# A change to a kernel

A Trainium2 kernel in raw Bass. Each change is traced through the code before it is run; then its result is given, and at the end why.

## The inputs

The reference program's inputs, by name, type and shape:

~~~text
x: float32 [3125, 128]
src: int32 [50000]
dst: int32 [50000]
edge_weight: float32 [50000]
L0_gnn_W: float32 [128, 128]
L0_gnn_a: float32 [256, 1]
L1_gnn_W: float32 [3, 128, 128]
L1_gnn_b: float32 [3, 128]
L2_gnn_W: float32 [5, 256, 256]
L2_gnn_w_ih: float32 [768, 256]
L2_gnn_w_hh: float32 [768, 256]
L2_gnn_b_ih: float32 [768]
L2_gnn_b_hh: float32 [768]
L2_gnn_l0_w: float32 [256, 384]
L2_gnn_l0_b: float32 [256]
L2_gnn_l1_w: float32 [128, 256]
L2_gnn_l1_b: float32 [128]
L3_gnn_W1: float32 [128, 128]
L3_gnn_b1: float32 [128]
L3_gnn_W2: float32 [128, 128]
L3_gnn_b2: float32 [128]
~~~

## The kernel

This version passes the check below. Parts that the changes do not touch are left out, as marked.

~~~python
import concourse.bass as bass
from concourse import mybir
from concourse.alu_op_type import AluOpType as ALU
from contextlib import ExitStack
N, D, E = 3125, 128, 50000
P = 125
T = N // P
CH = 500
NQ = CH // P
NC = N // CH
SC = NC + 1
LANE = 128
ROWS = (4, 4, 4, 4, 3, 3, 3)
FIRST = (0, 4, 8, 12, 16, 19, 22)
CHUNK = [c for c in range(SC) for _ in range(ROWS[c])]
ET = -(-E // LANE)
EG = 4
WIN = 512 // T
NW = -(-N // WIN)
WC = WIN * T
WH = -(-NW // LANE)
ROUND = 1.5 * 2.0 ** 23
S2 = 256
GL, CL = 5, 3
# ... lines 25 to 34 left out
TILES = NBATCH * BATCH
DIGIT = 56
ZF = 39
ZN = 490
ZW = 4 * ZN
TABLE = ZF * LANE * ZW
DUMP = N * N + 8192
FAR = 1000.0
# ... lines 43 to 48 stand in the diff
X = mybir.AxisListType.X
def gnn_kernel(nc, x, src, dst, ew, aW, aA, cW, cB, gW, wih, whh, bih, bhh, l0w, l0b, l1w, l1b,
               w1, b1, w2, b2, out):
    ctx = ExitStack()
    def dram(name, shape, dt=f32):
        return nc.dram_tensor(name, shape, dt).ap()
    WT = dram("WT", (TABLE, 1))
    sD = dram("sD", (1, N))
    digD = dram("digD", (EG * LANE, 8, LANE), f16)
    nearD = dram("nearD", (EG * LANE * LANE, 1))
    scatD = dram("scatD", (LANE, 2, TILES), i32)
# ... lines 60 to 64 left out
    xhD = dram("xhD", (P, T, D))
    hnD = dram("hnD", (P, T, 2, S2), f16)
    hTD = dram("hTD", (128, 2, N))
    xhTD = dram("xhTD", (128, N))
    x1D = dram("x1D", (P, T, D))
    xh1D = dram("xh1D", (P, T, D))
    x2D = dram("x2D", (P, T, D))
    with ctx:
        def sem(name):
            return ctx.enter_context(nc.semaphore(name))
        banks = ctx.enter_context(nc.psum_tensor("banks", [128, 8, 512], f32))
        PS = [banks[:, i, :] for i in range(8)]
        big = ctx.enter_context(nc.sbuf_tensor("big", [128, T * N // 2 + 1], f32))
        A = big[:].bitcast(f16)[0:P, 0:T * N].rearrange("p (t n) -> p t n", n=N)
        def kept(name, shape, dt=f32):
            return ctx.enter_context(nc.sbuf_tensor(name, shape, dt))
        col = kept("cols", [P, 4, T])
        ident = kept("ident", [128, 128])
        identh = kept("identh", [128, 128], f16)
# ... lines 84 to 89 stand in the diff
                return c.enter_context(nc.sbuf_tensor(name, shape, dt))
            ecol = room[:, 1, 0:4 * EG * LANE].rearrange("p (i e) -> p i e", i=4)
            edges = dict(
                ecol=ecol,
                comb=ecol[:, 0],
                sib=ecol[:, 1],
                keyc=ecol[:, 2],
                wc=ecol[:, 3],
                wp=room[:, 1, 4 * EG * LANE:6 * EG * LANE].bitcast(bf16).rearrange("p (e i) -> p e i", i=4),
                rank=sb("rank", [128, 1], i32),
                wcol=sb("wcol", [128, 2, SB * LANE]),
                visits=sb("visits", [1, 4, 160], i32),
                pairs=sb("pairs", [128, WC], f16),
                nodes=sb("nodes", [128, P], f16),
                first=sb("first", [128, NW]),
                place=sb("place", [128, EG * LANE]),
                past=sb("past", [128, NW]),
                dump=sb("dump", [128, 1]),
                rows=sb("rows", [8, RD, BATCH, 2, LANE], f16),
                scol=col[:, 0, :],
                trow=trow,
                ident=ident,
                identh=identh)
# ... lines 113 to 122 stand in the diff
    used = [0]
    def sb(name, shape, dt=f32):
        size, at = 1, used[0]
        for n in shape[1:]:
            size *= n
        used[0] += -(-size // (2 if dt == f16 else 1))
        assert used[0] <= T * N // 2, name
        v = big[0:shape[0], at:used[0]]
        if dt != f32:
            v = v.bitcast(dt)
        dims = " ".join(f"d{i}" for i in range(1, len(shape)))
        kw = {f"d{i}": shape[i] for i in range(2, len(shape))}
        return v[:, 0:size].rearrange(f"p ({dims}) -> p {dims}", **kw) if len(shape) > 2 else v[:, 0:size]
    return sb
def root(V_, done, y, v, tmp):
    done(V_.tensor_scalar(y.bitcast(i32), v.bitcast(i32), -0.5, float(0x5F3759DF), ALU.mult, ALU.add))
    for _ in range(3):
# ... lines 140 to 142 left out
def prepare(nc, sem, PS, big, edges, x, src, dst, ew, aW, aA, gW, wih, whh, l0w, l1w, w1, w2,
            digD, nearD, VD, whhD, l0D, l1D, w12D, xhD):
    with ExitStack() as c:
        sb = pieces(big)
        (ecol, wcol, wp, rank, visits, scol, trow, ident, identh, pairs, nodes, first, place, past, dump) = (edges[n] for n in (
            "ecol", "wcol", "wp", "rank", "visits", "scol", "trow", "ident", "identh", "pairs", "nodes", "first", "place", "past", "dump"))
# ... lines 149 to 157 left out
        over = sb("over", [128, 3, EG, NW])
# ... lines 159 to 164 left out
        part = sb("part", [128, EG, LANE])
# ... lines 166 to 173 left out
        low = sb("low", [128, WH])
# ... lines 175 to 206 left out
        loaded, a_in, w_in, g_in, rest_in, eloaded, ew_in, padded, made, chain = (
            sem(s) for s in ("loaded", "a_in", "w_in", "g_in", "rest_in", "eloaded", "ew_in", "padded", "made", "chain"))
        edge_t, edge_c, w_t, w_c, v_t, v_c, v_st = (
            sem(s) for s in ("edge_t", "edge_c", "w_t", "w_c", "v_t", "v_c", "v_st"))
        x_in, u_t, u_c, red_r, outs, cs_out, gathered, found, row_t, row_c, gath_t, gath_c, h_r, ht_t, ht_c, tr_t, tr_c = (
            sem(s) for s in ("x_in", "u_t", "u_c", "red_r", "outs", "cs_out", "gathered", "found", "row_t", "row_c", "gath_t", "gath_c",
                             "h_r", "ht_t", "ht_c", "tr_t", "tr_c"))
        dve_did = sem("dve_did")
        EDGES, CS, ABC, CAND, UPPER, TILES_, ROWS, REP, SCALED, DIGITS, LESS = range(1, 12)
        MADE, ALL = 7, 17
        def runs(nat, rows, cols, tr, per=4):
# ... lines 218 to 243 left out
        with nc.Block() as block:
            @block.gpsimd
            def _(pool):
# ... lines 247 to 252 left out
                g.memset(ident[:], 0.0).then_inc(made, 1)
                g.memset(identh[:], 0.0).then_inc(made, 1)
# ... lines 255 to 288 left out
            def _(sp):
# ... lines 290 to 303 left out
                for d_, s_ in ((whhD, whhT), (l0D, l0T), (l1D, l1T), (w12D, w12T)):
                    sp.dma_start(d_, s_[:].rearrange("p a b -> p (a b)")).then_inc(outs, 16)
# ... lines 306 to 308 left out
                for ch in range(SC):
                    tiles = slice(ch * NQ, min(T, (ch + 1) * NQ))
                    sp.wait_ge(h_r, ch + 1)
                    sp.dma_start(xhD[:, tiles, :], h[:, tiles, :]).then_inc(outs, 16)
                sp.wait_ge(outs, 16 * (7 + SC))
            @block.tensor
            def _(pe):
# ... lines 316 to 330 left out
                def feature_row(ch):
# ... lines 332 to 337 left out
                    nc.tensor.matmul(PS[(0, 5)[ch % 2]][0:P + 1, 0:w], ub[:], hT[:, ch * CH:ch * CH + w], start=True, stop=True).then_inc(tr_t, 1)
                pe.wait_ge(made, MADE)
                pe.wait_ge(loaded, 16)
# ... lines 341 to 399 left out
            def _(act):
                loads(act, src, ei[:, 0], eloaded)
                act.dma_start(aWN[:, 0, :], aW).then_inc(loaded, 16)
# ... lines 403 to 422 left out
                def affine(ch):
                    for q in range(wid(ch) // P):
                        j = ch * NQ + q
                        last = nc.scalar.activation(h[:, j, :], xn[:, j, :], ACT.Relu, bias=st[:, 3, j:j + 1], scale=st[:, 2, j:j + 1])
                    last.then_inc(h_r, 1)
                def turned(ch):
                    act.wait_ge(ht_t, ch + 1)
                    nc.scalar.copy(hT[:, ch * CH:ch * CH + wid(ch)], PS[6 + ch % 2][:, 0:wid(ch)]).then_inc(ht_c, 1)
# ... lines 431 to 460 left out
            def _(dve):
# ... lines 462 to 571 left out
                V_.scalar_tensor_tensor(digit(1), sq[:, :, 0], -0.5, tmp[:], ALU.mult, ALU.subtract).then_inc(dve_did, 1)
# ... lines 573 to 598 left out
                def rows_of(lo, hi):
                    for ch in range(lo, hi):
                        dve.wait_ge(tr_t, ch + 1)
                        V_.tensor_copy(trow[:, ch * CH:ch * CH + wid(ch)], PS[(0, 5)[ch % 2]][0:P + 1, 0:wid(ch)]).then_inc(tr_c, 1)
                rows_of(0, SC)
def counts(nc, sem, PS, banks, A, edges, sD, digD, scatD, WT):
    with ExitStack() as c:
        def sb(name, shape, dt=f32):
            return c.enter_context(nc.sbuf_tensor(name, shape, dt))
        scol, trow, comb, sib, keyc, wc, wp, rank, wcol, visits, pairs, nodes, first, place, past, dump = (edges[n] for n in (
# ... lines 609 to 617 left out
        (oh_made, win_r, win_out, late_r, x_made, x_prod, x_added, gap_r, eq_r, eq_used, outs, chain, dve_did) = (sem("w_" + n) for n in names)
        d_in = [sem(f"w_d{i}") for i in range(RD)]
# ... lines 620 to 635 left out
        with nc.Block() as block:
            @block.sync
            def _(sp):
                def digits(b):
                    tiles = slice(b * BATCH, (b + 1) * BATCH)
                    for side, lo in enumerate((2, 0)):
                        sp.dma_start(dig[lo:lo + 6, b % RD, :, side, :], digD[tiles, lo:lo + 6, :].rearrange("t k e -> k t e")).then_inc(d_in[b % RD], 16)
                sp.dma_start(sD, trow[P:P + 1, :]).then_inc(outs, 16)
# ... lines 644 to 651 left out
                sp.dma_start(scatD, scat).then_inc(outs, 16)
                sp.wait_ge(outs, 48)
            @block.vector
            def _(dve):
# ... lines 656 to 679 left out
                def more(w, n):
                    v0, v1 = span(dve, w)
                    off = dve.value_load(visits[0:1, 2, bass.ds(w, 1)], min_val=0, max_val=ET + SPAN + int(RAISE))
                    with dve.Fori(v0, v1) as v:
# ... lines 684 to 689 left out
                        V_.tensor_scalar(ohp[:, 0, 0], pairs[:], first[:, bass.ds(w, 1)], comb[:, bass.ds(t, 1)],
                                         ALU.subtract, ALU.is_equal).then_inc(x_made, 1)
                        dve.wait_ge(x_prod, v + 1)
                        part = A[:, :, bass.ds(w * WIN, n)]
                        V_.tensor_tensor(part, part, PS[0][0:P, 0:n * T].rearrange("p (n a) -> p a n", a=T), ALU.add).then_inc(x_added, 1)
# ... lines 695 to 697 left out
            def _(act):
                def same(b):
# ... lines 700 to 702 left out
                    nc.scalar.activation(eq[:, b % 2].rearrange("p t e -> p (t e)"), PS[2 + b % 2][:], ACT.Relu, bias=1.0, scale=2.0).then_inc(eq_r, 1)
                for w in range(NW):
                    act.wait_ge(win_r, w + 1)
                    nc.scalar.copy(A[:, :, cols(w)], PS[w % 2][0:P, 0:width(w)].rearrange("p (n a) -> p a n", a=T)).then_inc(win_out, 1)
# ... lines 707 to 709 left out
            def _(pe):
# ... lines 711 to 745 left out
class Done:
    def __init__(self, eng, sem):
        self.eng, self.sem, self.n = eng, sem, 0
    def __call__(self, ins, start=None):
        self.n += 1
        ins.then_inc(self.sem, 1)
        self.eng.wait_ge(self.sem, self.n if start is None else start + self.n)
def scatter(nc, pool, sems, lists, scatD, WT, first, end):
    got, added = sems
    stage = (0, SPLIT).index(first)
    pool.dma_start(lists[:], scatD[:, :, first:end]).then_inc(got, 16)
    pool.wait_ge(got, 16 * stage + 16)
    for t in range(first, end):
        nc.gpsimd.indirect_dma_start(out=WT, out_offset=bass.IndirectOffsetOnAxis(ap=lists[:, 0, t - first:t - first + 1], axis=0),
                                     in_=lists[:, 1, t - first:t - first + 1].bitcast(f32), in_offset=None,
# ... lines 761 to 773 stand in the diff
        junk = work[:, N:2 * N]
        early = room[0:P, 0, :].rearrange("p (t d) -> p t d", d=D)
        spare = room[:, 1, :]
        half = spare[0:P, 0:2 * CH].rearrange("p (h n) -> p h n", h=2)
        PT = spare[0:P, 2 * CH:2 * CH + TB].rearrange("p (r n) -> p r n", r=RP)
        both = spare[:, 2 * CH + TB:2 * CH + TB + HB]
        hT, e_ = both[:, 0:CH], both[0:P].rearrange("p (k d) -> p k d", d=D)
        W = spare[:, 2 * CH + TB + HB:2 * CH + TB + HB + D]
        mx = sb("mx", [P, 4, T])
        part = sb("part", [P, T, SC])
# ... lines 784 to 786 left out
        rs = sb("rsa", [P, 4, NQ])
        far = sb("far", [P, 1])
        nhalf = sb("nhalf", [P, 1])
        oneh = sb("oneh", [P, 1], f16)
        neg = work[:, 0:N].bitcast(f16).rearrange("p (h n) -> p h n", h=2)
        names = ("made", "loaded", "neg_r", "mx_r", "deg_r", "al_r", "l_r", "e_r", "p_r", "tp_r", "ev_r",
                 "mm_r", "hT_r", "o_r", "y_r", "exp_r", "x_in", "x1_r", "var_r", "rs_r", "deg_c", "xh_r", "xh_out", "chain", "pchain", "zero_r", "zeros")
# ... lines 794 to 799 stand in the diff
        segs = [list(range(FIRST[g], FIRST[g] + ROWS[g])) for g in range(SC)]
        steps = [(ch, g) for ch in range(SC) for g in range(SC)]
        units, cells = {}, {}
        for s, (ch, g) in enumerate(steps):
            for q in range(rows[ch]):
                units[s, q] = len(units)
            for j in segs[g]:
                cells[ch, j] = len(cells)
        unit_list, cell_list = list(units), list(cells)
        def slot(s, q):
            return z[:, (s % 2) * NQ + q, :]
        def cells_of(s):
            return [cells[steps[s][0], j] for j in segs[steps[s][1]]]
        def units_to(s):
            return units[s, rows[steps[s][0]] - 1] + 1
# ... lines 815 to 820 left out
        with nc.Block() as block:
            @block.sync
            def _(sp):
                sp.dma_start(W[:], aW).then_inc(loaded, 16)
                def fetch(s):
                    g = steps[s][1]
                    if s >= RX:
                        sp.wait_ge(mm_r, cells_of(s - RX)[-1] + 1)
                    sp.dma_start(xh[:, s % RX, 0:len(segs[g]), :], xhD[:, segs[g][0]:segs[g][-1] + 1, :]).then_inc(xh_in[s % RX], 16)
                def residual(ch):
# ... lines 831 to 833 left out
                    sp.dma_start(t[:, 0:rows[ch], :], xt[:, FIRST[ch]:FIRST[ch] + rows[ch], :]).then_inc(x_in, 16)
                def stores(ch):
                    tiles = slice(FIRST[ch], FIRST[ch] + rows[ch])
                    sp.wait_ge(x1_r, ch + 1)
                    sp.dma_start(x1D[:, tiles, :], t[:, 0:rows[ch], :]).then_inc(x1_out, 16)
                def normed(ch):
                    tiles = slice(FIRST[ch], FIRST[ch] + rows[ch])
                    sp.wait_ge(xh_r, ch + 1)
                    sp.dma_start(xh1D[:, tiles, :], y[:, 0:rows[ch], :]).then_inc(xh_out, 16)
# ... lines 843 to 849 left out
                for s, (ch, g) in enumerate(steps):
                    if s + 1 < len(steps):
# ... lines 852 to 854 left out
                        if s + 2 < len(steps):
                            fetch(s + 2)
                    if s == 0:
                        residual(0)
                    if s % 2 and 18 + s // 2 < ZF:
                        clear(18 + s // 2)
                    if ch and g == 5:
                        stores(ch - 1)
                    if ch and g == 6:
# ... lines 864 to 870 stand in the diff
                sp.wait_ge(zeros, 16 * ZF)
            @block.gpsimd
            def _(pool):
                nc.gpsimd.memset(zero[:], 0.0).then_inc(zero_r, 1)
                nc.gpsimd.memset(far[:], BIG).then_inc(made, 1)
                nc.gpsimd.memset(oneh[:], 1.0).then_inc(made, 1)
# ... lines 877 to 884 left out
                def factors(ch):
                    k = rows[ch]
                    v, y_, tmp, nb = (rs[:, i, 0:k] for i in range(4))
                    pool.wait_ge(var_r, ch + 1)
# ... lines 889 to 903 left out
            def _(act):
                act.wait_ge(made, 2)
                def shrink(s):
                    g = steps[s][1]
                    if s >= 2:
                        act.wait_ge(l_r, units_to(s - 2))
                    nc.scalar.activation(half[:, s % 2, 0:len(segs[g]) * P], trow[:, cols(g)], ACT.Copy, scale=ALPHA).then_inc(al_r, 1)
                shrink(0)
                for a in range(T):
                    if a >= 2:
                        act.wait_ge(mx_r, a - 1)
                    nc.scalar.activation(neg[:, a % 2, :], A[:, a, :], ACT.Relu, scale=-BIG, bias=far[:]).then_inc(neg_r, 1)
                shrink(1)
                act.wait_ge(mx_r, T + 1)
                def expo(s, q):
                    ch, g = steps[s]
                    w = len(segs[g]) * P
                    act.wait_ge(l_r, units[s, q] + 1)
                    nc.scalar.activation(slot(s, q)[:, 0:w], slot(s, q)[:, 0:w], ACT.Exp,
                                         bias=mx[:, 2, FIRST[ch] + q:FIRST[ch] + q + 1]).then_inc(e_r, 1)
                def evac(e):
                    act.wait_ge(tp_r, e + 1)
                    if e >= RP:
                        act.wait_ge(mm_r, e - RP + 1)
                    nc.scalar.copy(PT[:, e % RP, 0:width(e)], bank(e)[0:P, 0:width(e)]).then_inc(ev_r, 1)
# ... lines 929 to 933 left out
                def smooth(ch):
                    act.wait_ge(y_r, ch + 1)
                    nc.scalar.activation(e_[:, 0:rows[ch], :], y[:, 0:rows[ch], :], ACT.Exp).then_inc(exp_r, 1)
                def affine(ch):
                    act.wait_ge(rs_r, ch + 1)
                    end = ch == SC - 1
                    for q in range(rows[ch]):
                        last = nc.scalar.activation(early[:, FIRST[ch] + q, :] if end else y[:, q, :], t[:, q, :], ACT.Relu,
                                                    bias=rs[:, 3, q:q + 1], scale=rs[:, 1, q:q + 1])
                    last.then_inc(landed[3] if end else xh_r, 1)
                late = []
                for s, (ch, g) in enumerate(steps):
                    for q in range(rows[ch]):
                        expo(s, q)
                        if q == 0 and s and s + 1 < len(steps):
                            shrink(s + 1)
                        if q == 1 and s:
                            late += cells_of(s - 1)
                        if late:
                            evac(late.pop(0))
                    while len(late) > (0 if ch and g == 1 else 1):
                        evac(late.pop(0))
                    if ch and g == 1:
                        turned(ch - 1)
                    if ch and g == 3:
# ... lines 959 to 969 stand in the diff
                with pe.Fori(0, T) as j:
                    for a in range(T):
                        last = nc.tensor.matmul(PS[7][0:P, bass.ds(j, 1)], A[:, a, bass.ds(j * P, P)], oneh[:],
                                                start=(a == 0), stop=(a == T - 1))
                pe.sem_inc(deg_r, 1)
                pe.wait_ge(loaded, 16)
                def product(e):
                    ch, j = cell_list[e]
                    s = ch * SC + CHUNK[j]
                    pe.wait_ge(xh_in[s % RX], 16 * (s // RX) + 16)
# ... lines 980 to 982 left out
                    nc.tensor.matmul(PS[ch % 2][:, 0:width(e)], xh[:, s % RX, j - FIRST[CHUNK[j]], :], PT[:, e % RP, 0:width(e)],
                                     start=(j == 0), stop=(j == T - 1)).then_inc(mm_r, 1)
                def outer(ch):
                    pe.wait_ge(hT_r, ch + 1)
                    if ch:
                        pe.wait_ge(y_r, ch)
                    for q in range(rows[ch]):
                        last = nc.tensor.matmul(PS[6][0:P, q * D:(q + 1) * D], hT[:, q * P:(q + 1) * P], W[:], start=True, stop=True)
                    last.then_inc(o_r, 1)
                for s, (ch, g) in enumerate(steps):
# ... lines 993 to 995 left out
                    now = cells_of(s)
                    for n, e in enumerate(now):
                        if e >= 4:
                            pe.wait_ge(ev_r, e - 3)
                        for q in range(rows[ch]):
                            last = nc.tensor.transpose(bank(e)[0:P, q * P:(q + 1) * P], slot(s, q)[:, n * P:(n + 1) * P], ident[0:P, 0:P])
                        last.then_inc(tp_r, 1)
                        if s and n == min(1, len(now) - 1):
                            product(now[0] - 1)
                    for e in now[:-1]:
# ... lines 1006 to 1011 stand in the diff
                dn = Done(dve, chain)
                for a in range(T):
                    dve.wait_ge(neg_r, a + 1)
                    if a:
                        dve.wait_ge(mx_r, a)
                    V_.tensor_tensor_reduce(junk, trow[:], neg[:, a % 2, :], scale=1.0, scalar=-1e30, op0=ALU.subtract, op1=ALU.max,
                                            accum_out=mx[:, 0, a:a + 1]).then_inc(mx_r, 1)
                dve.wait_ge(mx_r, T)
                s_, top, lift, m = col[:, 0, :], mx[:, 0, :], mx[:, 1, :], mx[:, 2, :]
                dn(V_.tensor_tensor(m, s_, top, ALU.add))
                dn(V_.scalar_tensor_tensor(m, m, ALPHA, m, ALU.mult, ALU.max))
                dn(V_.scalar_tensor_tensor(m, top, -0.5 * BIG, m, ALU.is_gt, ALU.mult))
                V_.scalar_tensor_tensor(m, s_, ALPHA, m, ALU.mult, ALU.subtract).then_inc(mx_r, 1)
                dn(V_.tensor_scalar(lift, s_, 1.0 - ALPHA, None, ALU.mult))
                dve.wait_ge(mx_r, T + 1)
                def logit(s, q):
                    ch, g = steps[s]
                    w = len(segs[g]) * P
                    if not q:
                        dve.wait_ge(al_r, s + 1)
                        if s >= 2:
                            dve.wait_ge(tp_r, cells_of(s - 2)[-1] + 1)
                    V_.scalar_tensor_tensor(slot(s, q)[:, 0:w], trow[:, cols(g)], lift[:, FIRST[ch] + q:FIRST[ch] + q + 1],
                                            half[:, s % 2, 0:w], ALU.add, ALU.max).then_inc(l_r, 1)
                def weigh(u):
# ... lines 1037 to 1040 left out
                    V_.scalar_tensor_tensor(slot(s, q)[:, 0:w], slot(s, q)[:, 0:w], 2.0, A[:, a, cols(g)],
                                            ALU.min, ALU.mult, accum_out=part[:, a, g:g + 1]).then_inc(p_r, 1)
# ... lines 1043 to 1048 left out
                def scale(ch):
                    k = rows[ch]
                    dve.wait_ge(o_r, ch + 1)
                    if ch:
                        dve.wait_ge(xh_out, 16 * ch)
                    V_.tensor_tensor(y[:, 0:k, :], PS[6][0:P, 0:k * D].rearrange("p (k d) -> p k d", d=D),
                                     den[:, FIRST[ch]:FIRST[ch] + k][:, :, None].to_broadcast([P, k, D]), ALU.mult).then_inc(y_r, 1)
                def shape(ch):
# ... lines 1057 to 1072 left out
                    last.then_inc(var_r, 1)
                u = 0
                for s, (ch, g) in enumerate(steps):
# ... lines 1076 to 1080 left out
                    if ch:
                        if g == 1:
                            share(ch - 1)
                        if g == 3:
                            scale(ch - 1)
                        if g == 4:
                            shape(ch - 1)
                    if s == 2:
                        dve.wait_ge(deg_r, 1)
                        V_.tensor_scalar(col[:, 1, :], PS[7][0:P, 0:T], 1.0, None, ALU.add).then_inc(deg_c, 1)
                weigh(u - 1)
# ... lines 1092 to 1120 stand in the diff
        S, B0 = CL * SC, (CL - 1) * SC
        rows = [min(NQ, T - ch * NQ) for ch in range(SC)]
        k_of = lambda s: rows[s % SC]
        tiles_of = lambda s: slice(s % SC * NQ, s % SC * NQ + k_of(s))
        count = lambda s, second: s + 1 if s < B0 else B0 + 2 * (s - B0) + 1 + second
# ... lines 1126 to 1131 stand in the diff
                sp.wait_ge(agg_r, B0)
                sp.wait_ge(landed[4], 16 * SC)
                sp.dma_start(x2, x1D).then_inc(x1_in, 16)
                def rows_out(s):
                    sp.wait_ge(var_r, count(s, 1))
                    sp.dma_start(x2D[:, tiles_of(s), :], x2[:, tiles_of(s), :]).then_inc(x2_out, 16)
                def turned_out(s):
# ... lines 1139 to 1141 left out
                    for to in (hTD[:, 0, ch * CH:ch * CH + w], xhTD[:, ch * CH:ch * CH + w]):
                        sp.dma_start(to, hs[:, ch % 2, 0:w]).then_inc(hs_out[ch % 2], 16)
                for s in range(B0, S):
# ... lines 1145 to 1153 left out
            def _(pe):
                def outer(s):
                    k, l = k_of(s), s // SC
                    pe.wait_ge(aT_r, s + 1)
                    if s >= 2:
                        pe.wait_ge(y_r, s - 1)
                    for q in range(k):
                        last = nc.tensor.matmul(PS[2 + s % 2][0:P, q * D:(q + 1) * D], aT[:, q * P:(q + 1) * P], W[:, l, :], start=True, stop=True)
                    last.then_inc(o_r, 1)
                def turn(s):
                    ch = s - B0
                    pe.wait_ge(n_r, count(s, 1))
                    if ch >= 2:
                        pe.wait_ge(hs_r, ch - 1)
# ... lines 1168 to 1174 stand in the diff
                        pe.wait_ge(aT_r, s - 1)
                    for j in range(T):
                        if not ch and j % NQ == 0:
                            pe.wait_ge(g_r, SC * l + j // NQ + 1)
                        for part in range(2):
                            nc.tensor.matmul(PS[s % 2][:, 0:w], g[:, j, part, :], A[:, j, ch * CH:ch * CH + w],
                                             start=(j == 0 and part == 0), stop=False)
                        if j == 7 and s:
                            if s == 1:
                                pe.wait_ge(loaded, 32)
# ... lines 1185 to 1187 left out
                    for q in range(k_of(s)):
                        for part in range(2):
                            last = nc.tensor.matmul(PS[s % 2][:, q * P:(q + 1) * P], g[:, ch * NQ + q, part, :], identh[0:P, 0:P],
                                                    start=False, stop=(q == k_of(s) - 1 and part == 1))
                    last.then_inc(agg_r, 1)
# ... lines 1193 to 1197 left out
            def _(act):
                act.dma_start(W[:], cW.rearrange("l p d -> p l d")).then_inc(loaded, 16)
                act.dma_start(bias[:], cB.rearrange("(o l) d -> o l d", o=1).to_broadcast([P, CL, D])).then_inc(loaded, 16)
                def high(to, t):
                    nc.scalar.activation(to[:, t, 0, :], xr[:, t, :], ACT.Identity, scale=col[:, 3, t:t + 1]).then_inc(hi_r, 1)
                def highs(s):
                    act.wait_ge(x_r, s + 1)
                    for q in range(k_of(s)):
                        high(G[(s // SC + 1) % 2], s % SC * NQ + q)
                def norm1(s):
                    act.wait_ge(nb_r, count(s, 0))
                    for q in range(k_of(s)):
                        last = nc.scalar.activation(n[:, q, :], y[:, q, :], ACT.Identity, bias=st[:, 0, 3, q:q + 1], scale=st[:, 0, 2, q:q + 1])
                    last.then_inc(n_r, 1)
                def norm2(s):
                    act.wait_ge(nb_r, count(s, 1))
# ... lines 1214 to 1216 left out
                    for q in range(k_of(s)):
                        last = nc.scalar.activation(h[:, q, :], x2[:, s % SC * NQ + q, :], ACT.Relu, bias=st[:, 1, 3, q:q + 1], scale=st[:, 1, 2, q:q + 1])
                    last.then_inc(n_r, 1)
                    act.wait_ge(n_r, count(s, 1))
                    nc.scalar.activation(pair[:, tiles_of(s), 0, :], h[:, 0:k_of(s), :], ACT.Copy, scale=UP).then_inc(hi_r, 1)
                def out(s):
                    ch = s - B0
                    act.wait_ge(tr_r, ch + 1)
# ... lines 1225 to 1238 stand in the diff
                    act.wait_ge(agg_r, s + 1)
                    if s:
                        act.wait_ge(o_r, s)
                    nc.scalar.activation(aT[:, 0:w], PS[s % 2][:, 0:w], ACT.Copy, scale=1.0 / UP).then_inc(aT_r, 1)
                    act.wait_ge(y_r, s + 1)
                    nc.scalar.activation(y[:, 0:k_of(s), :], y[:, 0:k_of(s), :], ACT.Relu).then_inc(rl_r, 1)
                    if ch and l < CL - 1:
                        highs(s - 1)
# ... lines 1247 to 1251 left out
                    if ch == SC - 1 and l < CL - 1:
                        highs(s)
# ... lines 1254 to 1258 left out
            def _(dve):
                V_ = nc.vector
                dn = Done(dve, chain)
                def low(to, t):
                    return V_.scalar_tensor_tensor(to[:, t, 1, :], xr[:, t, :], col[:, 3, t:t + 1], to[:, t, 0, :], ALU.mult, ALU.subtract)
                def lows(s):
                    l, ch = divmod(s, SC)
                    dve.wait_ge(hi_r, T + l * T + ch * NQ + k_of(s))
                    for q in range(k_of(s)):
                        last = low(G[(l + 1) % 2], ch * NQ + q)
                    last.then_inc(g_r, 1)
                def front(s):
                    k, l, ch = k_of(s), s // SC, s % SC
                    dve.wait_ge(o_r, s + 1)
                    if s:
                        dve.wait_ge(n_r, count(s - 1, 0))
# ... lines 1275 to 1277 left out
                    last.then_inc(y_r, 1)
                def spread(v, s, second):
# ... lines 1280 to 1285 left out
                    V_.tensor_scalar(st[:, second, 0, 0:k_of(s)], mv[:, second, 0:k_of(s), 1], EPS, None, ALU.add).then_inc(var_r, 1)
                def scales(s, second):
                    k = k_of(s)
                    var, sd, inv, nb = (st[:, second, i, 0:k] for i in range(4))
                    dve.wait_ge(var_r, count(s, second))
                    root(V_, dn, inv, var, sd)
                    V_.scalar_tensor_tensor(nb, mv[:, second, 0:k, 0], -1.0, inv, ALU.mult, ALU.mult).then_inc(nb_r, 1)
                def total(s):
                    v = xr[:, tiles_of(s), :]
                    dve.wait_ge(n_r, count(s, 0))
                    V_.tensor_tensor(v, v, n[:, 0:k_of(s), :], ALU.add).then_inc(x_r, 1)
                    dve.wait_ge(x_r, s + 1)
                    if s >= B0:
                        u = x2[:, tiles_of(s), :]
                        dve.wait_ge(x1_in, 16)
                        dn(V_.tensor_tensor(u, u, v, ALU.add))
                        spread(u, s, 1)
                def pairs(s):
                    i = s - B0
# ... lines 1305 to 1320 stand in the diff
                    front(s)
                    if ch:
                        total(s - 1)
                    dve.wait_ge(rl_r, s + 1)
                    spread(y, s, 0)
                    if ch and l < CL - 1:
                        lows(s - 1)
# ... lines 1328 to 1339 left out
def recurrent(nc, sem, PS, bih, bhh, l0b, l1b, b1, b2, out, scat_sems, scatD, WT, VD, whhD, l0D, l1D, w12D, x2D, xhTD, hnD, hTD,
              big, A, ident, feat):
    with ExitStack() as c:
        def sb(name, shape, dt=f32):
            return c.enter_context(nc.sbuf_tensor(name, shape, dt))
        lists2 = sb("lists2", [128, 2, ET - SPLIT], i32)
        G = feat
# ... lines 1347 to 1349 left out
        aT = sb("aT2", [128, 2, CH])
# ... lines 1351 to 1357 left out
        (loaded, Ga_in, Gb_in, V_in, H_in, agg_r, aT_r, gate_r, curve_r, state_r, hn_out, tr_r, hi_r, lo_r, st_out, bs_r) = (sem("g_" + n) for n in names)
        rows = (4, 4, 4, 4, 3, 3, 3)
# ... lines 1360 to 1369 left out
        r_r, z_r, n_r = (lambda m, i=i: 3 * m + i for i in range(1, 4))
# ... lines 1371 to 1379 left out
        y1 = tb("y1", [128, CH])
# ... lines 1381 to 1392 left out
        (dense_in, x3_in, m0, a0, m1, a1, tr, x_r, chain, nb_r, xh_r, t2, t2c,
         agg, a_r, b_r, o_g, o_r, out0, out1, w_used, small, o1) = (sem("t_" + n) for n in names)
        w_in = [sem(f"t_w{i}") for i in range(RING)]
        h_in = [sem(f"t_h{i}") for i in range(HR)]
# ... lines 1397 to 1400 left out
        with nc.Block() as block:
            @block.gpsimd
            def _(pool):
                scatter(nc, pool, scat_sems, lists2, scatD, WT, SPLIT, ET)
            @block.sync
            def _(sp):
                sp.dma_start(V[:], VD[0].rearrange("p (a g) -> p a g", a=2)).then_inc(V_in, 16)
                sp.dma_start(U[:], whhD.rearrange("p (a g) -> p a g", a=2)).then_inc(loaded, 16)
                def state(l, ch):
# ... lines 1410 to 1414 left out
                    sp.dma_start(H[:, 0:halves(l), 0:wid(ch)], hTD[:, 0:halves(l), cols(ch)]).then_inc(H_in, 16)
                def states_out(l, ch):
                    for hf in range(2):
                        sp.wait_ge(state_r, hn_r(2 * (l * SC + ch) + hf))
                        sp.dma_start(hTD[:, hf, cols(ch)], HN[:, hf, 0:wid(ch)]).then_inc(hn_out, 16)
# ... lines 1420 to 1424 left out
                def dense(ch):
                    sp.dma_start(hT[:, ch % HR, :, 0:wid(ch)], hTD[:, :, cols(ch)]).then_inc(h_in[ch % HR], 16)
                    sp.dma_start(xT[:, ch % HR, 0:wid(ch)], xhTD[:, cols(ch)]).then_inc(h_in[ch % HR], 16)
                for l in range(GL):
# ... lines 1429 to 1431 left out
                    for ch in range(2, SC):
                        state(l, ch - 1)
                        if ch == SC - 1:
                            sp.wait_ge(agg_r, l * SC + SC)
                            if l < GL - 1:
                                sp.wait_ge(st_out, 16 * stored(l, KEPT - 1, 1))
                                sp.dma_start(G[:, 0:HELD], hnD[:, 0:HELD]).then_inc(Ga_in, 16)
# ... lines 1439 to 1446 left out
                        if ch == SC - 1 and l < GL - 1:
                            sp.wait_ge(st_out, 16 * stored(l, KEPT, 0))
                            sp.dma_start(G[:, HELD:first[KEPT]], hnD[:, HELD:first[KEPT]]).then_inc(Gb_in, 16)
# ... lines 1450 to 1457 left out
                sp.dma_start(x3[:], x2D).then_inc(x3_in, 16)
                sp.dma_start(W[:].rearrange("p a b -> p (a b)"), w12D).then_inc(x3_in, 16)
                for n, v in enumerate((b1, b2)):
                    sp.dma_start(bb[n:n + 1], v.rearrange("(o q d) -> o q d", o=1, q=1).to_broadcast([1, NQ, D])).then_inc(x3_in, 16)
# ... lines 1462 to 1467 left out
                for ch in range(SC):
                    sp.wait_ge(o_r, ch + 1)
# ... lines 1470 to 1474 left out
            def _(pe):
# ... lines 1476 to 1485 left out
                def add(l, ch, half, lo, hi):
                    s = l * SC + ch
                    if not lo:
                        if half and s > SC:
                            pe.wait_ge(aT_r, copied(s - 1, 1))
                        if not half and s >= 2:
                            pe.wait_ge(aT_r, copied(s - 2, 0))
# ... lines 1493 to 1497 left out
                    if hi == T and half == halves(l) - 1:
                        last.then_inc(agg_r, 1)
# ... lines 1500 to 1502 left out
                def gates(l, ch):
                    s, w = l * SC + ch, wid(ch)
                    pe.wait_ge(aT_r, copied(s, halves(l) - 1))
                    pe.wait_ge(H_in, 16 * (s + 1))
                    pe.wait_ge(V_in, 16 * (l + 1))
                    if not s:
                        pe.wait_ge(loaded, 48)
# ... lines 1510 to 1555 left out
                pe.wait_ge(aT_r, copied(STEPS - 1, 1))
# ... lines 1557 to 1626 left out
            def _(act):
                act.dma_start(bi[:], bih.rearrange("(c p) -> p c", p=128), allow_slow_non_contiguous=True).then_inc(loaded, 16)
                act.dma_start(bh[:], bhh.rearrange("(c p) -> p c", p=128), allow_slow_non_contiguous=True).then_inc(loaded, 16)
                act.wait_ge(bs_r, 1)
                def high(l, ch, hf):
                    if l == GL - 1:
                        return
                    e, k = 2 * (l * SC + ch) + hf, rows[ch]
                    act.wait_ge(tr_r, e + 1)
                    if ch >= KEPT:
                        act.wait_ge(agg_r, l * SC + SC)
                        to = G[:, first[ch]:first[ch] + k, 0, hf * 128:(hf + 1) * 128]
                    else:
                        n = stored(l, ch, hf)
                        if n:
                            act.wait_ge(st_out, 16 * n)
                        to = stg[:, 0:k, 0, :]
                    nc.scalar.activation(to, PS[6][0:P, 0:k * 128].rearrange("p (k d) -> p k d", k=k),
                                         ACT.Copy, scale=UP).then_inc(hi_r, 1)
                def copy(l, ch):
                    s, w = l * SC + ch, wid(ch)
                    act.wait_ge(agg_r, s + 1)
                    if s:
                        act.wait_ge(gate_r, z_g(2 * s - 1))
                    for half in range(halves(l)):
                        nc.scalar.activation(aT[:, half, 0:w], SUMS[s % 2][half][:, 0:w], ACT.Copy, scale=1.0 / UP).then_inc(aT_r, 1)
# ... lines 1653 to 1678 left out
                act.wait_ge(scat_sems[1], 16 * ET)
# ... lines 1680 to 1683 left out
                def affine(ch):
                    act.wait_ge(nb_r, ch + 1)
                    for q in range(rows[ch]):
                        last = nc.scalar.activation(xc[:, first[ch] + q, :], x3[:, first[ch] + q, :], ACT.Relu, bias=st[:, 3, q:q + 1], scale=st[:, 2, q:q + 1])
                    last.then_inc(xh_r, 1)
# ... lines 1689 to 1691 left out
                for i in range(SC + 2):
# ... lines 1693 to 1700 left out
                    if 1 <= i <= SC:
# ... lines 1702 to 1705 left out
                        nc.scalar.activation(y1[:, 0:w], PS[2][:, 0:w], ACT.Relu, bias=bl1[:, 0:1]).then_inc(a1, 1)
# ... lines 1707 to 1716 left out
                for ch in range(SC):
# ... lines 1718 to 1721 left out
                    nc.scalar.activation(o[:, ch % 2, 0:k, :], PS[ch][0:P, 0:k * D].rearrange("p (k d) -> p k d", d=D), ACT.Copy, scale=ALPHA).then_inc(small, 1)
            @block.vector
            def _(dve):
# ... lines 1725 to 1729 left out
                def low(l, ch, hf):
                    if l == GL - 1:
                        return
                    e, k = 2 * (l * SC + ch) + hf, rows[ch]
                    dve.wait_ge(hi_r, e + 1)
                    if ch >= KEPT:
                        hi, to = (G[:, first[ch]:first[ch] + k, part, hf * 128:(hf + 1) * 128] for part in range(2))
                    else:
                        hi, to = stg[:, 0:k, 0, :], stg[:, 0:k, 1, :]
                    V_.scalar_tensor_tensor(to, PS[6][0:P, 0:k * 128].rearrange("p (k d) -> p k d", k=k), UP,
                                            hi, ALU.mult, ALU.subtract).then_inc(lo_r, 1)
# ... lines 1741 to 1829 left out
~~~

## The check

Each version is built for the chip and then run in the instruction-level simulator with its race detector on. The run must end, and the outputs must be finite and agree with the reference within bounds. A version can fail by a data race, a semaphore race, a deadlock, NaN or inf, wrong values, a read of memory that it has not written, or a refusal by the build. The simulator fills memory that was never written with NaN and refuses most reads of bytes that still belong to an earlier tile. The race detector takes semaphore waits and drains, with what follows from them, as order. Queue order serves between TensorE's matmuls and transposes, except in the row-tile case below; on another engine it does not order a compute instruction's write after an earlier compute instruction's read, whatever the distance. It also counts as data races, when nothing orders them, two engines on one PSUM bank and 32-partition quadrant, reads included; two matmuls from different row tiles of one tiling mode into one bank and quadrant; and two Pool instructions in which different Q7 cores both read or both write the same 16 partitions, the cores being counted from each operand's start partition. A wait on an engine's compute instruction covers its earlier compute instructions. Most reads of SBUF or PSUM bytes last written under another tensor's name are refused, padding included.

## Change 1, to the kernel above

~~~diff
--- before.py
+++ after.py
@@ -43,6 +43,7 @@
 RAISE = 100000.0
 SPLIT = 70
 RP, RX = 3, 3
+WORK = 2 * NQ * CH + (RX + 2) * NQ * D
 assert TABLE >= DUMP + LANE and TABLE >= (N + 3) * N and PAD_SRC * N < DUMP
 f32, f16, bf16, i32 = mybir.dt.float32, mybir.dt.float16, mybir.dt.bfloat16, mybir.dt.int32
 ACT = mybir.ActivationFunctionType
@@ -84,6 +85,7 @@
         scat_sems = [sem("scat_" + n) for n in ("got", "added")]
         landed = [sem("early_" + n) for n in ("a", "b", "c", "d", "x1_out")]
         room = kept("room", [128, 2, T * D])
+        split = [sem("c_" + n) for n in ("hi_r", "g_r", "agg_r")]
         trow = room[0:P + 1, 0, 0:N]
         with ExitStack() as c:
             def sb(name, shape, dt=f32):
@@ -113,10 +115,12 @@
             prepare(nc, sem, PS, big, edges, x, src, dst, ew, aW, aA, gW, wih, whh, l0w, l1w, w1, w2,
                     digD, nearD, VD, whhD, l0D, l1D, w12D, xhD)
             counts(nc, sem, PS, banks, A, edges, sD, digD, scatD, WT)
-        attention(nc, sem, PS, x, aW, xhD, x1D, xh1D, A, trow[0:P], ident, identh, col, scat_sems, scatD, WT,
-                  room, landed)
-        feat = room[0:P].rearrange("p h n -> p (h n)").bitcast(f16).rearrange("p (t a d) -> p t a d", a=2, d=S2)
-        convolutions(nc, sem, PS, cW, cB, scat_sems, scatD, WT, x1D, x2D, hTD, xhTD, A, ident, identh, col, feat, landed)
+        with ExitStack() as c:
+            work = c.enter_context(nc.sbuf_tensor("work", [128, WORK], f32))
+            attention(nc, sem, PS, x, aW, xhD, x1D, xh1D, A, trow[0:P], ident, identh, col, scat_sems, scatD, WT,
+                      room, work, landed, split)
+            feat = room[0:P].rearrange("p h n -> p (h n)").bitcast(f16).rearrange("p (t a d) -> p t a d", a=2, d=S2)
+            convolutions(nc, sem, PS, cW, cB, scat_sems, scatD, WT, x1D, x2D, hTD, xhTD, A, ident, identh, col, feat, work, landed, split)
         recurrent(nc, sem, PS, bih, bhh, l0b, l1b, b1, b2, out, scat_sems, scatD, WT, VD, whhD, l0D, l1D, w12D, x2D, xhTD, hnD, hTD,
                   big, A, ident, feat)
 def pieces(big):
@@ -761,13 +765,13 @@
                                      compute_op=ALU.add).then_inc(added, 16)
         pool.wait_ge(added, 16 * (t + 1))
 GROUPS = ((0, 0, 2 * NQ), (1, 2 * NQ, 4 * NQ), (2, 4 * NQ, FIRST[SC - 1]))
-def attention(nc, sem, PS, x, aW, xhD, x1D, xh1D, A, trow, ident, identh, col, scat_sems, scatD, WT, room, landed):
+def attention(nc, sem, PS, x, aW, xhD, x1D, xh1D, A, trow, ident, identh, col, scat_sems, scatD, WT, room, work, landed, split):
     with ExitStack() as c:
         def sb(name, shape, dt=f32):
             return c.enter_context(nc.sbuf_tensor(name, shape, dt))
         zero = sb("zero0", [128, 1, ZN])
         ZB, XB, TB, HB = 2 * NQ * CH, RX * NQ * D, RP * CH, NQ * D
-        work = sb("work", [P, ZB + XB + 2 * HB])
+        work = work[0:P, :]
         z = work[:, 0:ZB].rearrange("p (u n) -> p u n", n=CH)
         xh = work[:, ZB:ZB + XB].rearrange("p (r k d) -> p r k d", r=RX, d=D)
         y, t = (work[:, ZB + XB + i * HB:ZB + XB + (i + 1) * HB].rearrange("p (k d) -> p k d", d=D) for i in range(2))
@@ -794,6 +798,8 @@
         (made, loaded, neg_r, mx_r, deg_r, al_r, l_r, e_r, p_r, tp_r, ev_r,
          mm_r, hT_r, o_r, y_r, exp_r, x_in, x1_r, var_r, rs_r, deg_c, xh_r, xh_out, chain, pchain, zero_r, zeros) = (sem("a0_" + n) for n in names)
         x1_out = landed[4]
+        hi_r, g_r, agg_r = split
+        G = work[:, 0:T * D].bitcast(f16).rearrange("p (t h d) -> p t h d", h=2, d=D)
         xh_in = [sem(f"a0_xh{i}") for i in range(RX)]
         xt = x.rearrange("(k p) d -> p k d", p=P)
         rows = ROWS
@@ -864,7 +870,7 @@
                         normed(ch - 1)
                         residual(ch)
                 sp.wait_ge(l_r, len(unit_list))
-                for s_, lo, hi in GROUPS:
+                for s_, lo, hi in (GROUPS[0], GROUPS[2]):
                     sp.wait_ge(xh_out, 16 * (CHUNK[hi - 1] + 1))
                     sp.dma_start(early[:, lo:hi, :], xh1D[:, lo:hi, :]).then_inc(landed[s_], 16)
                 stores(SC - 1)
@@ -959,11 +965,27 @@
                         smooth(ch - 1)
                     if ch and g == 6:
                         affine(ch - 1)
-                for e in late + cells_of(len(steps) - 1):
+                late += cells_of(len(steps) - 1)
+                evac(late.pop(0))
+                s_, lo, hi = GROUPS[1]
+                act.wait_ge(l_r, len(unit_list))
+                act.wait_ge(xh_out, 16 * (CHUNK[hi - 1] + 1))
+                act.dma_start(early[:, lo:hi, :], xh1D[:, lo:hi, :]).then_inc(landed[s_], 16)
+                for e in late:
                     evac(e)
+                def highs(lo, hi):
+                    for j in range(lo, hi):
+                        nc.scalar.activation(G[:, j, 0, :], early[:, j, :], ACT.Identity, scale=col[:, 3, j:j + 1]).then_inc(hi_r, 1)
                 turned(SC - 1)
-                smooth(SC - 1)
-                affine(SC - 1)
+                for s_, lo, hi in GROUPS:
+                    act.wait_ge(landed[s_], 16)
+                    highs(lo, hi)
+                    if s_ == 0:
+                        smooth(SC - 1)
+                    if s_ == 1:
+                        affine(SC - 1)
+                act.wait_ge(landed[3], 1)
+                highs(FIRST[SC - 1], T)
             @block.tensor
             def _(pe):
                 pe.wait_ge(made, 2)
@@ -1006,6 +1028,16 @@
                         product(e)
                 product(len(cells) - 1)
                 outer(SC - 1)
+                for j in range(T):
+                    if j % NQ == 0:
+                        pe.wait_ge(g_r, j // NQ + 1)
+                    for part in range(2):
+                        nc.tensor.matmul(PS[0][:, 0:CH], G[:, j, part, :], A[:, j, 0:CH], start=(j == 0 and part == 0), stop=False)
+                for q in range(NQ):
+                    for part in range(2):
+                        last = nc.tensor.matmul(PS[0][:, q * P:(q + 1) * P], G[:, q, part, :], identh[0:P, 0:P],
+                                                start=False, stop=(q == NQ - 1 and part == 1))
+                last.then_inc(agg_r, 1)
             @block.vector
             def _(dve):
                 V_ = nc.vector
@@ -1092,29 +1124,41 @@
                 share(SC - 1)
                 scale(SC - 1)
                 shape(SC - 1)
-def convolutions(nc, sem, PS, cW, cB, scat_sems, scatD, WT, x1D, x2D, hTD, xhTD, A, ident, identh, col, feat, landed):
+                for lo in range(0, T, NQ):
+                    hi = min(T, lo + NQ)
+                    dve.wait_ge(hi_r, hi)
+                    for s_, first_, _ in GROUPS:
+                        if first_ == lo:
+                            dve.wait_ge(landed[s_], 16)
+                    if hi > FIRST[SC - 1] >= lo:
+                        dve.wait_ge(landed[3], 1)
+                    for j in range(lo, hi):
+                        last = V_.scalar_tensor_tensor(G[:, j, 1, :], early[:, j, :], col[:, 3, j:j + 1], G[:, j, 0, :], ALU.mult, ALU.subtract)
+                    last.then_inc(g_r, 1)
+def convolutions(nc, sem, PS, cW, cB, scat_sems, scatD, WT, x1D, x2D, hTD, xhTD, A, ident, identh, col, feat, work, landed, split):
     with ExitStack() as c:
         def sb(name, shape, dt=f32):
             return c.enter_context(nc.sbuf_tensor(name, shape, dt))
-        lists1 = sb("lists1", [128, 2, SPLIT], i32)
         words = feat[:].rearrange("p t a d -> p (t a d)")
         xr = words.bitcast(f32).rearrange("p (a t d) -> p a t d", a=2, t=T)[:, 0]
         x2 = words.bitcast(f32).rearrange("p (a t d) -> p a t d", a=2, t=T)[:, 1]
         pair, odd = (words.rearrange("p (a t h d) -> p a t h d", a=2, t=T, h=2)[:, i] for i in range(2))
-        G = (sb("G1", [P, T, 2, D], f16)[:], odd)
-        aT = sb("aT1", [128, CH])
+        KT, KD = T * D, NQ * D
+        G = (work[0:P, 0:KT].bitcast(f16).rearrange("p (t h d) -> p t h d", h=2, d=D), odd)
+        y, n, h = (work[0:P, KT + i * KD:KT + (i + 1) * KD].rearrange("p (k d) -> p k d", d=D) for i in range(3))
+        aT = work[:, KT + 3 * KD:KT + 3 * KD + CH]
+        hs = work[:, KT + 3 * KD + CH:KT + 3 * KD + 3 * CH].rearrange("p (h n) -> p h n", h=2)
+        LT = KT + 3 * KD + 3 * CH
+        lists1 = work[:, LT:LT + 2 * SPLIT].bitcast(i32).rearrange("p (h t) -> p h t", h=2)
         W = sb("cWs", [128, CL, D])
         bias = sb("cBs", [P, CL, D])
-        y = sb("y1", [P, NQ, D])
-        n = sb("n1", [P, NQ, D])
-        h = sb("h1", [P, NQ, D])
-        hs = sb("hs1", [128, 2, CH])
         stats = sb("stats1", [P, NQ, 6])
         mv = sb("mv1", [P, 2, NQ, 2])
         st = sb("st1", [P, 2, 4, NQ])
-        names = ("loaded", "hi_r", "g_r", "agg_r", "aT_r", "o_r", "y_r", "rl_r", "var_r", "nb_r", "n_r",
+        names = ("loaded", "aT_r", "o_r", "y_r", "rl_r", "var_r", "nb_r", "n_r",
                  "x_r", "chain", "x1_in", "x2_out", "pair_r", "tr_r", "hs_r", "hs_out0", "hs_out1")
-        (loaded, hi_r, g_r, agg_r, aT_r, o_r, y_r, rl_r, var_r, nb_r, n_r,
+        (hi_r, g_r, agg_r) = split
+        (loaded, aT_r, o_r, y_r, rl_r, var_r, nb_r, n_r,
          x_r, chain, x1_in, x2_out, pair_r, tr_r, hs_r, hs_out0, hs_out1) = (sem("c_" + i) for i in names)
         hs_out = (hs_out0, hs_out1)
         assert CL == 3
@@ -1126,6 +1170,7 @@
         with nc.Block() as block:
             @block.gpsimd
             def _(pool):
+                pool.wait_ge(landed[4], 16 * SC)
                 scatter(nc, pool, scat_sems, lists1, scatD, WT, 0, SPLIT)
             @block.sync
             def _(sp):
@@ -1168,7 +1213,7 @@
                     for q in range(k_of(s)):
                         last = nc.tensor.transpose(PS[4 + ch % 2][:, q * P:(q + 1) * P], h[:, q, :], ident[0:P, 0:P])
                     last.then_inc(tr_r, 1)
-                for s in range(S):
+                for s in range(1, S):
                     l, ch = divmod(s, SC)
                     w, g = k_of(s) * P, G[l % 2]
                     if s >= 2:
@@ -1225,14 +1270,6 @@
                     if ch >= 2:
                         act.wait_ge(hs_out[ch % 2], 32 * (ch // 2))
                     nc.scalar.copy(hs[:, ch % 2, 0:k_of(s) * P], PS[4 + ch % 2][:, 0:k_of(s) * P]).then_inc(hs_r, 1)
-                for ch in range(SC):
-                    for s_, lo, hi in GROUPS:
-                        if lo == ch * NQ:
-                            act.wait_ge(landed[s_], 16)
-                    if ch == FIRST[SC - 1] // NQ:
-                        act.wait_ge(landed[3], 1)
-                    for q in range(rows[ch]):
-                        high(G[0], ch * NQ + q)
                 for s in range(S):
                     l, ch = divmod(s, SC)
                     w = k_of(s) * P
@@ -1305,16 +1342,6 @@
                     dve.wait_ge(hi_r, T * CL + i + 1)
                     V_.scalar_tensor_tensor(pair[:, tiles_of(s), 1, :], h[:, 0:k_of(s), :], UP, pair[:, tiles_of(s), 0, :],
                                             ALU.mult, ALU.subtract).then_inc(pair_r, 1)
-                for ch in range(SC):
-                    dve.wait_ge(hi_r, ch * NQ + rows[ch])
-                    for s_, lo, hi in GROUPS:
-                        if lo == ch * NQ:
-                            dve.wait_ge(landed[s_], 16)
-                    if ch == FIRST[SC - 1] // NQ:
-                        dve.wait_ge(landed[3], 1)
-                    for q in range(rows[ch]):
-                        last = low(G[0], ch * NQ + q)
-                    last.then_inc(g_r, 1)
                 dve.wait_ge(loaded, 32)
                 for s in range(S):
                     l, ch = divmod(s, SC)
~~~

### Trace

1. The hunks in order.
 - `WORK` = 2·4·500 + 5·4·128 = 6560 words.
 - `split`: three semaphores in the outer context.
 - A `work` tensor spans `attention` and `convolutions` and is freed before `recurrent`.
 - `attention` takes `work[0:P, :]`, names `hi_r, g_r, agg_r`, and lays `G` over `work[:, 0:3200]`.
 - SP loads groups 0 and 2; ACT loads group 1.
 - The ACT tail gains `highs`, the PE tail the s=0 aggregation into `PS[0]`, the DVE tail the low parts.
 - `convolutions` cuts `G[0]`, y, n, h, aT, hs and lists1 from `work`; Pool gains a `landed[4]` wait; PE starts at s=1; the first ACT and DVE loops go.

2. Layout. In attention, z is words 0..4000 (eight slots of 500), xh 4000..5536, y 5536..6048, t 6048..6560, which equals `WORK`. In convolutions, G[0] is 0..3200, y 3200..3712, n to 4224, h to 4736, aT to 5236, hs to 6236, lists1 to 6376. All fit and are disjoint. f16 G has 6400 elements = 25·2·128.

3. Space per partition. Kept: big 39063·4 = 156252, cols 400, ident 512, identh 256, room 25600, together 183020. `work` is 26240, giving 209260. Convolutions add W 1536, bias 1536, stats 96, mv 64, st 128: 212620. The Trainium skill gives about 208 KiB usable, about 212,800, so about 200 bytes remain; rounding each tensor to 32 bytes costs well under 100. Attention holds the same `work` as before, so its total does not grow. It fits.

4. Does `highs` overwrite z while PE still transposes it? G[j] covers words 128j..128j+128, so j=0..7 hits slots 0..2 and j=24 ends in slot 6. ACT first runs every remaining `evac(e)`, each with `act.wait_ge(tp_r, e + 1)`. The last waits for the final transpose, and that follows DVE's `weigh` and ACT's own `expo`. Every z access has ended. DVE's writes to `G[:, j, 1, :]` follow `dve.wait_ge(hi_r, hi)`, so they inherit this.

5. Loads into `early`, which lies over trow. ACT waits `l_r` for all units; each first logit of a step waits `al_r`, so both DVE and ACT readers of trow are finished. Group 1 is tiles 8..16, chunks 2 and 3: `16 * (CHUNK[15] + 1)` = 64. Group 0 needs 32, group 2 (tiles 16..22) needs 96. Could another store's early increments fill a count? `scale(ch)` waits `xh_out` 16·ch before rewriting y, and `normed(ch)` waits for `xh_r` after that, so these stores are serial. The counts mean what they say.

6. Does the new ACT order hang? After the loop `late` holds at most one cell, then gets three. One evac, then waits on `l_r` and `xh_out`, both already reachable: ACT's last `expo` waited for the same `l_r` count, and SP's `normed(3)` needs only affine(3) at ch=4, g=6. `turned(6)` follows all evacs, so `product` of the last cell can run. `highs(0, 8)` waits `landed[0]`, which SP issues before `stores(6)` and which needs nothing later. `smooth(6)` needs y_r 7, from `scale(6)` after `outer(6)`; PE's `outer(6)` precedes its g_r waits. `affine(6)` needs Pool's factors after `shape(6)`, and DVE runs `shape(SC - 1)` before its new loop. No cycle.

7. The DVE loop. lo=0: hi_r 4, `landed[0]`. lo=8: hi_r 12, `landed[1]`. lo=16: `landed[2]`. lo=20: hi=24 > 22 >= 20, so `landed[3]`. lo=24: hi_r 25, already past. The highs run 0..8, 8..16, 16..22, 22..25 in order with one increment each. Seven g_r increments result, and PE at j=24 waits 7. `early[:, 22:25]` is written by ACT's affine; ACT's own `act.wait_ge(landed[3], 1)` covers its read.

8. Who writes `col[:, 3, :]` before the new, earlier readers? Its writer is among omitted lines, presumably Pool after `deg_c`. ACT has already passed `rs_r` 6 in affine(5), and a wait on Pool covers its earlier instructions. If the write precedes the factors, as the early `deg_c` at s==2 suggests, it is covered; the place itself is unseen. DVE inherits it through hi_r.

9. `PS[0]` in attention. Chunk 6 accumulated there, since 6 % 2 = 0. The body of `turned` is omitted, but `outer(6)` waits `hT_r` 7, which marks that copy done, before the new matmuls in PE order. First matmul has start=True, clearing the bank's bits; 49 further aggregation and 8 identity matmuls accumulate in 500 fp32 columns, one bank. f16 operands with K=125 and M=128 are legal. Loop variables `part`, `s_` and `_` are local to their engine functions, so the `part` tile used by `weigh` is not shadowed.

10. Counts into convolutions. hi_r starts at 25, g_r at 7, agg_r at 1: exactly what the removed loops and s=0 produced. `lows` waits T + l·T + ..., PE waits `SC * l + ...`, ACT waits `s + 1`. At s=1, j==7, the `loaded` wait of 32 precedes the outer product of step 0. `PS[1]` was last read by turned(5), covered by PE's hT_r wait. The semaphores live in the outer context, so their values carry.

11. Reuse of `work` in convolutions. lists1 at 6236..6376 lies in t. The outstanding reader is the x1 store: `pool.wait_ge(landed[4], 16 * SC)` = 112 is the full total of seven stores. ACT's affine(6), the other reader, is complete by ACT's own landed[3] wait before its stream leaves the block. What carries that to Pool is the block boundary; the scatter into WT already needs SP's closing `zeros` wait to reach Pool there. aT covers xh slots, written by ACT after agg_r 1, hence after all products. hs lies over xh slot 2, y and t, first written at step 14 or later. n lies over slot 7 and xh slot 0, behind the same chain.

12. W and bias now fall where zero0, mx and part lay. The clears are complete by `sp.wait_ge(zeros, 16 * ZF)`, and mx and part had their last uses in `share(6)` or before it, upstream of y_r and ACT's tail. All new views are filled before use: aT on 128 partitions by a copy of a 128-row output, lists1 by its whole DMA, under the one name `work`.

13. Does `total(s)` overwrite xr while earlier reads are open? Its wait on n_r follows y_r, o_r, aT_r, agg_r and g_r, so both ACT's highs and DVE's lows are done.

14. Weighing: no certain fault was found. The riskiest accesses are G over z, closed by the evac waits on `tp_r`, and lists1 over t, closed by `landed[4]`. What remains is the unseen writer of `col[:, 3, :]` and the about 200 bytes of space. The forecast is that the version passes.

Verdict before the run: it passes the check (chance of passing: 82 in 100).

### Result

The version passed the check. It also gave the right result on a Trainium2 chip.

## Why change 1 passed

A near version failed with a data race:

~~~text
RaceCondition: Single-core race (core 0)
WRITE(work) without proper synchronization with prior op READ(work) that updates early_x1_out to 112, but this WRITE only waited on early_x1_out >= 96. Both are SDMA packets (numbered per (queue, engine) ring, over the whole run, in the order their producers registered them): prior is packets on HWDGE queue of SP (qSPDynamicHW) engines 0,1,2,3,4 (#337 on engine 0); current is packets on SWDGE queue 0 (qPoolDynamic) engines 0,1,2,3,4,5,6,7,8,9,10,11,12,13,14,15 (#10 on engine 0): different DMA queues, and nothing but a waited semaphore orders packets across queues. Remedy: wait the earlier DMA' [cut]
[cut]
~~~

From that version to this one:

~~~diff
--- before.py
+++ after.py
@@ -1171,4 +1171,5 @@
             @block.gpsimd
             def _(pool):
+                pool.wait_ge(landed[4], 16 * SC)
                 scatter(nc, pool, scat_sems, lists1, scatD, WT, 0, SPLIT)
             @block.sync
~~~

The easiest place to break is `lists1`, now words 6236..6376 of `work`. In `attention`, `t` holds words 6048..6560. The last `sp.dma_start(x1D[:, tiles, :], t[:, 0:rows[ch], :])`, at ch=6, reads 3·128 = 384 words, 6048..6432, so it covers all of `lists1`.

SP closes that block with `sp.wait_ge(zeros, 16 * ZF)`, which does not wait for this store. Pool's first DMA in `convolutions` is the `lists1` load from its own queue. The added `pool.wait_ge(landed[4], 16 * SC)` waits for 16·7 = 112, all seven stores.

The near version lacks only that line. Its message names a WRITE(work) on `qPoolDynamic` against a READ(work) on SP's queue that brings `early_x1_out` to 112, with only 96 waited. Engines 0 to 4 fit the store: 125 partitions give k = 5 by the Trainium skill's divisor rule. The 96 likely comes from SP's earlier waits, in lines left out.

SP's own `landed[4]` wait in `convolutions` guards the x2 load and does not hold Pool. Before change 1 `lists1` was a tensor of its own.

The deciding rule is in both message and skill: DMAs on different queues are ordered only by a waited completion semaphore.

The trace in hindsight. Step 11 decided it: it found `lists1` inside `t`, named the x1 store as the open reader and closed it with the 112 wait.

Step 7 is false in "hi_r 25, already past": the largest earlier DVE wait there is 24, so 25 is a fresh wait. The order still holds.

Step 11 leaves `hs` thinly closed: its words 6048..6236 also lie under that store. The guard is SP's `landed[4]` wait, then `x1_in`, which DVE awaits before `u` is formed.

Steps 4, 8, 9 and 12 lean on left-out lines: the wait before the transposes, the writer of `col[:, 3, :]`, the body of `turned`, and `share`. Step 12 also guesses addresses. The pass settles the spare space and, for the checker, the `col` order.

To carry over. When a buffer is moved into a tensor shared by two blocks, list the DMAs of the earlier block that still read those bytes, and check that the queue making the first new write waits for their full semaphore count, itself or through a chain of waits as for `hs`; another engine's wait or the issuer's other waits need not cover it.
